# Batched cross-attention with residual, then a feed-forward layer with routed low-rank experts

A Trainium2 kernel in raw Bass, and a series of changes to it. Each change is traced through the code, then its result is given.

The kernel runs one batch element at a time, a first one, a `Fori` of middle ones and a last one, and then a feed-forward stage over `CH` column blocks. The sync engine moves data by DMA; the tensor engine computes scores, transposes and products; the scalar engine makes the high parts, exponentials and normalisations; the vector engine makes the low parts, statistics and residuals; the GPSIMD engine makes reciprocal roots, staging and gating. Each fp32 operand is split into a high and a low part, so one product becomes three matmuls. In the batch stages transposes go through the two slots of the PSUM tensor `work`, counted by `filled` and `drained`. Every order between engines and DMAs comes from counted semaphores.

## The inputs

The reference program's inputs, by name, type and shape:

~~~text
x: float32 [8, 224, 2048]
ctx_4096: float32 [8, 750, 2048]
L0_ffn_base_w: float32 [2048, 2048]
L0_ffn_base_b: float32 [2048]
L0_ffn_A: float32 [64, 2048]
L0_ffn_B: float32 [16, 2048, 64]
L0_ffn_router_w: float32 [16, 2048]
~~~

## The kernel

This version passes the check below. Parts that the changes do not touch are left out, as marked.

~~~python
import math
from contextlib import ExitStack
import concourse.bass as bass
from concourse import mybir
ALU = mybir.AluOpType
ACT = mybir.ActivationFunctionType
AX = mybir.AxisListType
F32 = mybir.dt.float32
F32R = mybir.dt.float32r
P = 128
BANK = 512
EPS = 1e-5
TOP_EPS = 1e-6
SCALING = 0.5
STATS = 6
def as_f32(ap):
    return ap.bitcast(F32)
def at_least(eng, sem, value):
    if isinstance(value, int) and value <= 0:
        return
    eng.wait_ge(sem, value)
ROUTE = 22
HN_AT = 2
LN1_AT = (4, 6)
QT_AT = (8, 10, 12, 14)
GT_AT = (18, 20)
NEXT_AT = (21, 22)
FIRST_W_AT = (22, 23)
SPLIT_G_AT = 14
ROUTE_EXP_AT = 7
ROUTE_AT = {6: (0, 2), 8: (2, 5), 9: (5, 8), 10: (8, 11), 12: (11, 14), 13: (14, 17), 14: (17, 20), 15: (20, ROUTE)}
def build_identity(pool, ident, sem):
    pool.memset(ident[:, :], 0.0).then_inc(sem, 1)
    pool.wait_ge(sem, 1)
    pool.affine_select(out=ident[:, :], in_=ident[:, :], compare_op=ALU.not_equal, fill=1.0, base=0,
                       pattern=[[-1, P]], channel_multiplier=1).then_inc(sem, 1)
def xattn_ffn_kernel(nc, x, ctx, W, bias, Bw, ctxT, arT, out):
    NB, LQ, D = x.shape
    LK = ctx.shape[1]
    E, R = Bw.shape[0], Bw.shape[2]
    QT = LQ // 2
    NQ = 2
    KD = D // P
    NT = -(-LK // P)
    FULL = LK // P
    REST = LK - FULL * P
    CH = D // BANK
    RE = R + E
    G = R * E
    KG = G // P
    LOGITS = 16
    assert LQ == NQ * QT and D == CH * BANK and RE <= P and G % P == 0
    T = NB * LQ
    TT = T // P
    KB = KG
    KW = W.shape[1] // P
    K = KB + KW
    NC = D // BANK
    OT = BANK // P
    PK = 4
    NP = K // PK
    BP = KB // PK
    RING = 3
    XP = KW // 4
    EP = PK * P // R
    WB = 2
    assert T % P == 0 and TT % 2 == 0 and NP % RING == 0 and K % WB == 0 and D == W.shape[0]
    x2_d = nc.dram_tensor("x2_scratch", [T, D], F32).ap()
    xT_d = nc.dram_tensor("xT_scratch", [P, KD, T], F32).ap()
    gT_d = nc.dram_tensor("gT_scratch", [P, KG, T], F32).ap()
# ... lines 71 to 73 left out
    NX = KD // 4
    NG = KG // 4
    def group(name, n):
        return [(name, i) for i in range(n)]
    CP = 2
    NPC = KD // CP
    LR = 4
    HR = 2
    X2T_BEFORE = (NPC - 3, NPC - 2, NPC - 1)
    BEFORE = group("x2T", NX)
    HID_EARLY = KD - 7
    OLD = [("hid", 0), ("hN", 0)]
    JOBS = {
# ... lines 87 to 92 left out
    BY_ACT = ("qT", "x2T", "eT")
    TIMES = {"pre": 1, "first": 1, "mid": NB - 2, "last": 1, "tail": 1}
# ... lines 95 to 106 left out
    def job_no(stage, b, name, n=0):
        return number(stage, b, (name, n), {j[0] for jobs in JOBS.values() for j in jobs})
    def act_no(stage, b, name, n=0):
        return number(stage, b, (name, n), BY_ACT)
    def slot_of(stage, name, n=0):
        return JOBS[stage].index((name, n)) % 2
    with ExitStack() as stack:
        def sb(name, shape, dt=F32, of=stack):
            return of.enter_context(nc.sbuf_tensor(name, shape, dt))
        def sb_in(name, shape, of):
            low = sb(name + "_l", shape, F32R, of)
            size = 4 * math.prod(shape[1:])
            return low, nc.alloc_sbuf_tensor_at(name + "_in", shape, F32, offset=nc.sbuf_base - size)
        def sem(name):
            return stack.enter_context(nc.semaphore(name))
# ... lines 122 to 143 left out
        NR = 4
# ... lines 145 to 176 left out
        def a_block(par, k):
            if k < KB:
                return ag_h[par][:, k, :], ag_l[par][:, k, :]
            return ax_h[par][:, k - KB, :], ax_l[par][:, k - KB, :]
        scores = stack.enter_context(nc.psum_tensor("scores", [P, NQ, 2 * BANK], F32))
        work = stack.enter_context(nc.psum_tensor("work", [P, 2, 2 * BANK], F32))
        def place(stage, name, n=0):
            if stage == "pre" and n >= 2:
                return scores[:, n - 2, :]
            return work[:, slot_of(stage, name, n), :]
        CUT = LK - 2 * P
        S_OFF = BANK - CUT
# ... lines 189 to 194 left out
        FIRST_W = 4
        def w_bank(c, k):
            if isinstance(c, int) and c == 0 and k < FIRST_W:
                return work[:, k // 2, (k % 2) * BANK:(k % 2 + 1) * BANK]
            return wT[:, k % WB, :]
# ... lines 200 to 252 left out
        out_stored = [sem(f"out_stored{i}") for i in range(2)]
        def score_done(eng, b, j):
            if j < NPC - 1:
                eng.wait_ge(score_step, b * (NPC - 1) + j + 1)
            else:
                eng.wait_ge(scores_done, b * NQ + NQ)
        def rows_of(t):
            return P if t < FULL else REST
        LOADS = [OT if p < BP else 1 for p in range(NP)]
        def piece_count(c, p):
            mine = [j for j in range(NP) if j % RING == p % RING]
            total = 16 * sum(LOADS[j] for j in mine)
            return c * total + 16 * sum(LOADS[j] for j in mine if j <= p)
        def load_piece(eng, c, p):
# ... lines 267 to 277 left out
        OVER_NT_AT = 14
        GT_TAIL_AT = 18
        FIRST_G_AT, FIRST_X_AT = 16, (21, 22, 23, 23)
        SECOND_G_AT, SECOND_X_AT = 5, (7, 9, 11, 12)
        block = stack.enter_context(nc.Block())
        @block.sync
        def _(sp):
            def load_raw(b, c):
                cols = slice(c * BANK, (c + 1) * BANK)
                sp.dma_start(raw_in[:, 0:FULL, cols],
                             ctx[b, 0:FULL * P, cols].rearrange("(t p) d -> p t d", p=P)).then_inc(raw_loaded[c], 16)
                sp.dma_start(raw_in[0:REST, FULL, cols], ctx[b, FULL * P:LK, cols]).then_inc(raw_loaded[c], 16)
            def load_ctxT(b, j):
                sp.dma_start(ctxT_in[:, j % LR, :, :], ctxT[b, j]).then_inc(ctx_loaded[j % LR], 16)
            def one(b, stage):
                last = stage == "last"
                if not last:
                    if stage == "first":
                        sp.wait_ge(filled, job_no("pre", 0, "qT", NX - 1) + 1)
                    else:
                        sp.wait_ge(filled, job_no("mid", b, "x2T", 0))
                    sp.dma_start(xn[:, :, :], x_v[b + 1]).then_inc(xn_loaded, 16)
                for j in range(LR, NPC):
                    score_done(sp, b, j - LR)
                    load_ctxT(b, j)
                if stage != "first":
                    sp.wait_ge(filled, job_no(stage, b, "x2T", NX - 1) + 1)
                sp.dma_start(x2[:, :, :], x_v[b]).then_inc(xres_loaded, 16)
                if not last:
                    for j in range(LR):
                        score_done(sp, b, NPC - LR + j)
                        load_ctxT(b + 1, j)
                for c in range(CH):
                    if not last:
                        sp.wait_ge(val_used, b * (CH * NT) + (c + 1) * NT)
                        load_raw(b + 1, c)
                    if last and c == 0:
                        sp.wait_ge(filled, job_no(stage, b, "eT", NQ - 1) + 1)
                        sp.wait_ge(xT_stored, (NB - 2) * 16)
                        sp.wait_ge(gT_stored, (NB - 2) * 16)
                        load_tile(0, 0)
                    if stage != "first" and c == 0:
                        store_xT(b - 1)
                done = 0
                if last:
                    done = (CH - 1) * BANK
                    sp.wait_ge(x2_done, b * (NQ * CH) + NQ * (CH - 1))
                    sp.dma_start(x2_v[b][:, :, 0:done], x2[:, :, 0:done]).then_inc(x2_stored, 16)
                if stage != "first":
                    store_gT(b - 1, drained_gT=job_no(stage, b, "gT", NG - 1) + 1)
                sp.wait_ge(x2_done, (b + 1) * (NQ * CH))
                sp.dma_start(x2_v[b][:, :, done:D], x2[:, :, done:D]).then_inc(x2_stored, 16)
            def store_xT(b):
                sp.wait_ge(xT_staged, (b + 1) * NX)
                sp.dma_start(xT_d[:, :, bass.ds(b * LQ, LQ)], xT_st[:, :, :]).then_inc(xT_stored, 16)
            def store_gT(b, drained_gT):
                sp.wait_ge(drained, drained_gT)
                sp.dma_start(gT_d[:, :, bass.ds(b * LQ, LQ)], gT_st[:, :, :]).then_inc(gT_stored, 16)
            def load_tile(c, t):
                g = c * TT + t
                at_least(sp, ag_low, g)
                sp.dma_start(a_raw[:, 0:KB, :], gT_d[:, :, bass.ds(t * P, P)]).then_inc(ag_loaded, 16)
                at_least(sp, ax_low, g * XP)
                sp.dma_start(a_raw[:, KB:K, :], xT_d[:, :, bass.ds(t * P, P)]).then_inc(ax_loaded, 16)
            def load_res(c, t, par, half):
                at_least(sp, out_stored[par], half * 16)
                sp.dma_start(res[:, par, :], x2_d[bass.ds(t * P, P), bass.ds(c * BANK, BANK)]).then_inc(
                    res_loaded[par], 16)
            def load_bias(c):
                at_least(sp, res_ready, c * TT)
                sp.dma_start(bias_b[:, :], bias[bass.ds(c * BANK, BANK)].unsqueeze(0).to_broadcast([P, BANK])
                             ).then_inc(bias_loaded, 16)
            def next_piece(c, p):
                sp.wait_ge(w_filled, c * K + (p + 1) * PK)
                if p + RING < NP:
                    load_piece(sp, c, p + RING)
                else:
                    load_piece(sp, c + 1, p + RING - NP)
            def pair(c, i):
                for par in range(2):
                    load_tile(c, i * 2 + par)
                    load_res(c, i * 2 + par, par, c * (TT // 2) + i)
# ... lines 360 to 369 left out
                    pair(c, i)
            for c in range(CH):
                cols = slice(c * BANK, (c + 1) * BANK)
                sp.dma_start(xn[:, :, cols], x_v[0][:, :, cols]).then_inc(x_first[c], 16)
            for j in range(LR):
                load_ctxT(0, j)
            for c in range(CH):
                load_raw(0, c)
            sp.dma_start(ar_in[:, :, :], arT).then_inc(ar_loaded, 16)
            one(0, "first")
            with sp.Fori(1, NB - 1) as b:
                one(b, "mid")
            one(NB - 1, "last")
            load_piece(sp, 0, RING - 1)
# ... lines 384 to 394 left out
            store_gT(NB - 1, drained_gT=job_no("tail", NB, "gT", NG - 1) + 1)
            sp.wait_ge(xT_stored, NB * 16)
            sp.wait_ge(gT_stored, NB * 16)
            with sp.Fori(2, TT // 2) as i:
                pair(0, i)
# ... lines 400 to 403 left out
        def _(pe):
            def take(no):
                at_least(pe, drained, no - 1)
            def scores_of(b, stage):
# ... lines 408 to 418 left out
                for j in range(NPC - 1):
                    if stage != "first" and j in X2T_BEFORE:
                        x2T_of(stage, b, b - 1, x2, (X2T_BEFORE.index(j),))
                    pe.wait_ge(ctx_ready, b * NPC + j + 1)
                    for k in range(CP * j, CP * j + CP):
                        for q in reversed(range(NQ)):
                            if stage != "first" and k == 0:
                                pe.wait_ge(x2_done, b * (NQ * CH) - q * NQ)
                            last = products(k, q)
                    last.then_inc(score_step, 1)
                if stage != "first":
                    x2T_of(stage, b, b - 1, x2, (X2T_BEFORE.index(NPC - 1),))
                pe.wait_ge(ctx_ready, b * NPC + NPC)
                for q in range(NQ):
                    for k in range(KD - CP, KD):
                        last = products(k, q)
                    last.then_inc(scores_done, 1)
            def transpose_rows(stage, b, name, src, n):
                if stage != "pre":
                    take(job_no(stage, b, name, n))
                for i in range(4):
                    k = 4 * n + i
                    for q in range(NQ):
                        at = (i // 2) * BANK + (i % 2) * LQ + q * QT
                        last = pe.transpose(place(stage, name, n)[:, at:at + QT],
                                            src[:, q, k * P:(k + 1) * P], ident[0:QT, 0:QT])
                last.then_inc(filled, 1)
            def hidden_of(stage, b, lo=0, hi=KD):
                if stage == "tail":
# ... lines 448 to 453 left out
                for k in range(lo, hi):
                    if k % 4 == 0:
                        pe.wait_ge(drained, job_no(stage, b, "x2T", k // 4) + 1)
                    pe.matmul(out, ar_h[:, k, :], nT_h[:, k, :], start=(k == 0), stop=False)
                    pe.matmul(out, ar_h[:, k, :], nT_l[:, k, :], start=False, stop=False)
                    last = pe.matmul(out, ar_l[:, k, :], nT_h[:, k, :], start=False, stop=(k == KD - 1))
                if hi == KD:
                    last.then_inc(filled, 1)
            def x2T_of(stage, b, of, src, groups=range(NX)):
                pe.wait_ge(ln2_done, (of + 1) * NQ)
                for n in groups:
                    transpose_rows(stage, b, "x2T", src, n)
            def hidden_back(stage, b):
                take(job_no(stage, b, "hN"))
                pe.wait_ge(drained, job_no(stage, b, "hid") + 1)
                slot = slot_of(stage, "hN")
                for q in range(NQ):
                    last = pe.transpose(work[0:QT, slot, q * RE:(q + 1) * RE],
                                        hT[:, q * QT:(q + 1) * QT], ident[0:RE, 0:RE])
                last.then_inc(filled, 1)
            def exps_T(stage, b):
                for q in range(NQ):
# ... lines 476 to 478 left out
                    for t in range(NT):
                        at = (t // 3) * BANK + (t % 3) * QT
                        last = pe.transpose(work[:, slot, at:at + QT],
                                            prob[:, q, t * P:(t + 1) * P], ident[0:QT, 0:QT])
                    last.then_inc(filled, 1)
            def outputs_of(stage, b):
                pe.wait_ge(drained, job_no(stage, b, "eT", NQ - 1) + 1)
                for e in range(CH * NT):
                    c, t = e // NT, e % NT
# ... lines 488 to 498 left out
                        transpose_rows(stage, b, "qT", xn, QT_AT.index(e))
                    if t == 0 and c >= 2:
                        pe.wait_ge(x2_done, b * (NQ * CH) + NQ * (c - 1))
                    pe.wait_ge(val_ready, b * (CH * NT) + e + 1)
                    for q in range(NQ):
                        out = scores[0:QT, (c + 1) % 2, q * BANK:(q + 1) * BANK]
                        rows = rows_of(t)
                        eh, el = eT_h[0:rows, q, t, :], eT_l[0:rows, q, t, :]
                        vh, vl = val_h[0:rows, e % NR, :], raw[0:rows, t, c * BANK:(c + 1) * BANK]
                        pe.matmul(out, eh, vh, start=(t == 0), stop=False)
                        pe.matmul(out, eh, vl, start=False, stop=False)
                        last = pe.matmul(out, el, vh, start=False, stop=(t == NT - 1))
                    last.then_inc(val_used, 1)
            def one(b, stage):
                scores_of(b, stage)
                if stage != "first":
                    x2T_of(stage, b, b - 1, x2, (NX - 1,))
                    hidden_of(stage, b, 0, HID_EARLY)
                exps_T(stage, b)
                if stage != "first":
                    hidden_of(stage, b, HID_EARLY, KD)
                outputs_of(stage, b)
            def gated_tail():
                pe.wait_ge(gated_done, NB * NQ)
                for n in range(NG):
                    transpose_rows("tail", NB, "gT", gated, n)
            def transpose_weights(c, k):
# ... lines 526 to 528 left out
                if isinstance(c, int) and c == 0 and k < FIRST_W:
                    pe.wait_ge(drained, job_no("last", NB - 1, "gT", k // 2) + 1)
                elif isinstance(c, int) and c == 0 and k < FIRST_W + WB:
                    pe.wait_ge(x2_done, NB * NQ * CH)
                else:
                    pe.wait_ge(w_ready, c * K + k - WB + 1)
# ... lines 535 to 538 left out
            def start_tile(g):
                if isinstance(g, int) and g < 2:
                    pe.wait_ge(x2_done, (NB - 1) * (NQ * CH) + NQ * (CH - 1))
                else:
                    pe.wait_ge(out_ready, g - 1)
                pe.wait_ge(ag_low, g + 1)
# ... lines 545 to 554 left out
            def tile(g, par):
                start_tile(g)
                for k in range(K):
                    block_products(g, k, par)
# ... lines 559 to 592 left out
            def x2T_last(n):
                for q in range(NQ):
                    pe.wait_ge(ln2_last[q], n + 1)
                transpose_rows("tail", NB, "x2T", x2, n)
# ... lines 597 to 608 left out
        def _(act):
            def high(stage, b, name, n, out, cols, width):
                act.wait_ge(filled, job_no(stage, b, name, n) + 1)
                src = place(stage, name, n).rearrange("p (k c) -> p k c", k=cols)[:, :, 0:width]
                act.activation(out, src, ACT.Copy).then_inc(high_done, 1)
            def ctx_high(b, j):
                if j >= HR:
                    score_done(act, b, j - HR)
                act.wait_ge(ctx_loaded[j % LR], (b * (NPC // LR) + j // LR + 1) * 16)
                act.activation(ctxT_h[j % HR][:, :, :], ctxT_in[:, j % LR, :, :],
                               ACT.Copy).then_inc(ctx_high_done, 1)
            def four_blocks(tile, n):
                return tile[:, 4 * n:4 * n + 4, :].rearrange("p (k i) c -> p k (i c)", k=2)
            def quarter(tile, i, rstd, bias, sem_done):
                cols = slice(i * BANK, (i + 1) * BANK)
                act.activation(tile[:, 0, cols], tile[:, 0, cols], ACT.Identity, bias=bias[:, 0:1],
                               scale=rstd[:, 0:1]).then_inc(sem_done, 1)
            def normalise(out, tile, q, rstd, bias, sem_done):
                act.activation(out[:, q, :], tile[:, q, :], ACT.Identity, bias=bias[:, q:q + 1],
                               scale=rstd[:, q:q + 1]).then_inc(sem_done, 1)
            def value_high(b, e):
                at_least(act, val_used, b * (CH * NT) + e - NR + 1)
                c, t = e // NT, e % NT
                if t == 0:
                    act.wait_ge(raw_loaded[c], b * 32 + 32)
                rows = rows_of(t)
                act.activation(val_h[0:rows, e % NR, :], raw_in[0:rows, t, c * BANK:(c + 1) * BANK],
                               ACT.Copy).then_inc(val_high, 1)
            def exponentials(b, q):
                act.wait_ge(max_ready, b * NQ + q + 1)
                act.activation(prob[:, q, 0:LK], all_scores(q), ACT.Exp, bias=nmax[:, q:q + 1],
                               scale=1.0, accum_out=rsum[:, q:q + 1]).then_inc(exp_done, 1)
            def routing_exp(of):
                act.wait_ge(route, of * ROUTE + 2)
                act.activation(t16[1][:, :, :], t16[0][:, :, :], ACT.Exp).then_inc(rexp_done, 1)
            def one(b, stage):
                for j in range(0 if stage == "first" else HR, NPC):
                    ctx_high(b, j)
                    if stage != "first" and j in (3, 4):
                        if j == 3:
                            act.wait_ge(bias2, b)
                            act.wait_ge(x2_stored, b * 16)
                        normalise(x2, x2, j - 3, rs2, nb2, ln2_done)
                    if stage == "first" and j == 3:
                        act.wait_ge(ar_loaded, 16)
                        act.activation(ar_h[:, :, :], ar_in[:, :, :], ACT.Copy).then_inc(ar_high, 1)
                    if stage != "first" and j >= NPC - 2:
                        n = j - (NPC - 2)
                        high(stage, b, "x2T", n, four_blocks(nT_h, n), 2, 2 * LQ)
                    if j in (2, 4, 5, 6):
                        value_high(b, (2, 4, 5, 6).index(j))
                if stage != "first":
                    high(stage, b, "x2T", 2, four_blocks(nT_h, 2), 2, 2 * LQ)
                exponentials(b, 0)
                if stage != "first":
                    high(stage, b, "x2T", NX - 1, four_blocks(nT_h, NX - 1), 2, 2 * LQ)
                exponentials(b, 1)
                for q in range(NQ):
                    high(stage, b, "eT", q, eT_h[:, q, :, :].rearrange("p (k i) c -> p k (i c)", k=2), 2, 3 * QT)
                if stage == "last":
                    for p in range(RING - 1):
                        load_piece(act, 0, p)
                for e in range(NR, CH * NT):
                    value_high(b, e)
                    if stage == "last" and e == SPLIT_G_AT:
                        split_g(0, 0)
                    if stage != "last" and e in LN1_AT:
                        if e == LN1_AT[0]:
                            act.wait_ge(bias1, b + 2)
                        normalise(xn, xn, LN1_AT.index(e), rs1, nb1, ln1_done)
                    if stage != "first" and e == ROUTE_EXP_AT:
                        routing_exp(b - 1)
                    if stage != "last" and e - 3 in QT_AT:
                        n = QT_AT.index(e - 3)
                        if stage == "mid" and n == 0:
                            act.wait_ge(xT_staged, b * NX)
                        high(stage, b, "qT", n, four_blocks(nT_h, n), 2, 2 * LQ)
                if stage != "last":
                    for j in range(HR):
                        if j == 0:
                            act.wait_ge(scores_done, b * NQ + NQ)
                        ctx_high(b + 1, j)
            def weight_high(c, k):
                act.wait_ge(w_filled, c * K + k + 1)
                act.activation(w_hl[:, k, 0, :], w_bank(c, k), ACT.Copy).then_inc(w_high, 1)
            def split_g(g, par):
                act.wait_ge(ag_loaded, g * 16 + 16)
                act.activation(ag_h[par][:, :, :], a_raw[:, 0:KB, :], ACT.Copy).then_inc(ag_high, 1)
            def split_x(g, par, parts=range(XP)):
                act.wait_ge(ax_loaded, g * 16 + 16)
                for i in parts:
                    part = slice(4 * i, 4 * i + 4)
                    act.activation(ax_h[par][:, part, :], a_raw[:, KB:K, :][:, part, :],
                                   ACT.Copy).then_inc(ax_high, 1)
            def split_high(g, par):
                if not (isinstance(g, int) and g < 2):
                    act.wait_ge(tile_done, g - 1)
                split_g(g, par)
                split_x(g, par)
            def store(c, t, par):
                act.wait_ge(out_ready, c * TT + t + 1)
                act.dma_start(out[bass.ds(t * P, P), bass.ds(c * BANK, BANK)], res[:, par, :]).then_inc(
                    out_stored[par], 16)
            def store_last(c):
                store(c - 1, TT - 1, 1)
# ... lines 714 to 740 left out
            with act.Fori(1, NB - 1) as b:
                one(b, "mid")
            one(NB - 1, "last")
            def normalise_last(i):
                if i == 0:
                    act.wait_ge(bias2, NB)
                    act.wait_ge(x2_stored, (NB + 1) * 16)
                quarter(x2, i, rs2, nb2, ln2_last[0])
            def x2T_last(n):
                high("tail", NB, "x2T", n, four_blocks(nT_h, n), 2, 2 * LQ)
            def over_nT():
                act.wait_ge(xT_staged, NB * NX)
            def first_x(parts):
                act.wait_ge(xT_stored, NB * 16)
                split_x(1, 1, parts)
            def hooks_of(c):
                def second_g():
                    act.wait_ge(tile_done, c * TT)
                    split_g(c * TT + 1, 1)
# ... lines 760 to 762 left out
                return hooks
            act.wait_ge(val_ready, NB * CH * NT)
            for k in range(FIRST_W):
                weight_high(0, k)
            act.wait_ge(val_used, NB * CH * NT)
            split_x(0, 0)
            hooks = {OVER_NT_AT: over_nT, K: lambda: routing_exp(NB - 1), FIRST_G_AT: lambda: split_g(1, 1)}
# ... lines 770 to 783 left out
        def _(dve):
            def low(stage, b, name, n, high_part, low_part, cols, width):
                dve.wait_ge(high_done, act_no(stage, b, name, n) + 1)
                src = place(stage, name, n).rearrange("p (k c) -> p k c", k=cols)[:, :, 0:width]
                dve.tensor_tensor(low_part, src, as_f32(high_part), ALU.subtract).then_inc(drained, 1)
            def ctx_low(b, j):
                dve.wait_ge(ctx_high_done, b * NPC + j + 1)
                dve.tensor_tensor(ctxT_l[:, j % LR, :, :], ctxT_in[:, j % LR, :, :],
                                  as_f32(ctxT_h[j % HR][:, :, :]), ALU.subtract).then_inc(ctx_ready, 1)
            def four_blocks(tile, n):
                return tile[:, 4 * n:4 * n + 4, :].rearrange("p (k i) c -> p k (i c)", k=2)
            def value_low(b, e):
                c, t = e // NT, e % NT
                dve.wait_ge(val_high, b * (CH * NT) + e + 1)
                cols = slice(c * BANK, (c + 1) * BANK)
                rows = rows_of(t)
                dve.tensor_tensor(raw[0:rows, t, cols], raw_in[0:rows, t, cols], as_f32(val_h[0:rows, e % NR, :]), ALU.subtract).then_inc(val_ready, 1)
            def stats(tile, st, sem_stat, i):
                q, c = i // CH, i % CH
                dve.bn_stats(st[:, q, c, :], tile[:, q, c * BANK:(c + 1) * BANK]).then_inc(sem_stat, 1)
            def aggregate(st, mv, sem_aggr):
                for q in range(NQ):
                    dve.bn_aggr(mv[:, q, :], st[:, q, :, :].rearrange("p c s -> p (c s)")).then_inc(sem_aggr, 1)
            def variance(mv, ve, sem_aggr, sem_var, n):
                dve.wait_ge(sem_aggr, n * NQ + NQ)
                dve.tensor_scalar(ve[:, :], mv[:, :, 1], EPS, None, ALU.add).then_inc(sem_var, 1)
            def shift(mv, rs, nb, sem_rstd, sem_bias, n):
                dve.wait_ge(sem_rstd, n + 1)
                dve.scalar_tensor_tensor(nb[:, :], mv[:, :, 0], -1.0, rs[:, :], ALU.mult,
                                         ALU.mult).then_inc(sem_bias, 1)
            def row_max(b):
                for q in range(NQ):
                    dve.wait_ge(scores_done, b * NQ + q + 1)
                    dve.reduce_max(nmax[:, q:q + 1], all_scores(q), AX.X,
                                   negate=True).then_inc(max_ready, 1)
            def residual(b, c):
                if c == 0:
# ... lines 821 to 823 left out
                    dve.wait_ge(rinv_ready, b + 1)
                dve.wait_ge(val_used, b * (CH * NT) + (c + 1) * NT)
                for q in range(NQ):
                    cols = slice(c * BANK, (c + 1) * BANK)
                    dve.scalar_tensor_tensor(x2[:, q, cols], scores[0:QT, (c + 1) % 2, q * BANK:(q + 1) * BANK],
                                             rinv[:, q:q + 1], x2[:, q, cols], ALU.mult,
                                             ALU.add).then_inc(x2_done, 1)
            def hidden_out(stage, b):
                dve.wait_ge(filled, job_no(stage, b, "hid") + 1)
                dve.tensor_copy(hT[:, :], hid_place(stage)).then_inc(drained, 1)
            def hidden_back(stage, b):
                dve.wait_ge(filled, job_no(stage, b, "hN") + 1)
                dve.tensor_copy(hn[:, :, :].rearrange("p q r -> p (q r)"),
                                work[0:QT, slot_of(stage, "hN"), 0:NQ * RE]).then_inc(drained, 1)
            def wide(v):
                return v.unsqueeze(2).to_broadcast([QT, NQ, E])
# ... lines 840 to 869 left out
            def run_route(stage, b, of, lo, hi):
                steps = route_steps(stage, b, of)
                assert len(steps) == ROUTE
                for n in range(lo, hi):
                    if n == 0:
                        dve.wait_ge(drained, job_no(stage, b, "hN") + 1)
                    else:
                        dve.wait_ge(route, of * ROUTE + n)
# ... lines 878 to 880 left out
            def gated_T(stage, b, of, n):
                if n == 0:
                    at_least(dve, gT_stored, of * 16)
                dve.wait_ge(filled, job_no(stage, b, "gT", n) + 1)
                src = work[:, slot_of(stage, "gT", n), :].rearrange("p (k c) -> p k c", k=2)[:, :, 0:2 * LQ]
                dve.tensor_copy(four_blocks(gT_st, n), src).then_inc(drained, 1)
            def one(b, stage):
                old, new = stage != "first", stage != "last"
                x2T_low = lambda n: low(stage, b, "x2T", n, four_blocks(nT_h, n), four_blocks(nT_l, n), 2, 2 * LQ)
                for j in range(NPC):
                    if j >= HR or stage == "first":
                        ctx_low(b, j)
                    if old and j < 2:
                        if j == 0:
                            dve.wait_ge(x2_done, b * (NQ * CH))
                        for i in range(4 * j, 4 * j + 4):
                            stats(x2, st2, stat2, i)
                        if j == 1:
                            dve.wait_ge(stat2, b * (NQ * CH))
                    if old and j == 2:
                        aggregate(st2, mv2, aggr2)
                        variance(mv2, ve2, aggr2, var2, b - 1)
                    if old and j == 3:
                        shift(mv2, rs2, nb2, rstd2, bias2, b - 1)
                    if stage == "first" and j == 3:
                        dve.wait_ge(ar_high, 1)
                        dve.tensor_tensor(ar_l[:, :, :], ar_in[:, :, :], as_f32(ar_h[:, :, :]),
                                          ALU.subtract).then_inc(ar_ready, 1)
                    if new and j in (3, 4):
                        if j == 3:
                            dve.wait_ge(xn_loaded, b * 16 + 16)
                        for i in range(4 * (j - 3), 4 * (j - 3) + 4):
                            stats(xn, st1, stat1, i)
                        if j == 4:
                            dve.wait_ge(stat1, b * (NQ * CH) + 2 * NQ * CH)
                    if new and j == 5:
                        aggregate(st1, mv1, aggr1)
                        variance(mv1, ve1, aggr1, var1, b + 1)
                    if new and j == 6:
                        shift(mv1, rs1, nb1, rstd1, bias1, b + 1)
                    if old and j >= NPC - 2:
                        x2T_low(j - (NPC - 2))
                    if j >= NPC - 2:
                        value_low(b, 2 * (j - (NPC - 2)))
                        value_low(b, 2 * (j - (NPC - 2)) + 1)
                if old:
# ... lines 927 to 932 left out
                    low(stage, b, "eT", q, three(eT_h), three(eT_l), 2, 3 * QT)
                if old:
                    hidden_out(stage, b)
                for e in range(NR, CH * NT):
                    value_low(b, e)
                    c, t = e // NT, e % NT
                    if old and e == HN_AT + 3:
                        hidden_back(stage, b)
                    if old and e in ROUTE_AT:
                        run_route(stage, b, b - 1, *ROUTE_AT[e])
                    if new and e - 3 in QT_AT:
                        n = QT_AT.index(e - 3)
                        low(stage, b, "qT", n, four_blocks(nT_h, n), four_blocks(nT_l, n), 2, 2 * LQ)
# ... lines 946 to 949 left out
                    if not new and c >= 1 and t in (4, 5):
                        if t == 4:
                            dve.wait_ge(x2_done, b * (NQ * CH) + c * NQ)
                        stats(x2, st2, stat2, (t - 4) * CH + c - 1)
                if not new:
# ... lines 955 to 960 left out
            def weight_low(c, k):
                dve.wait_ge(w_high, c * K + k + 1)
                dve.tensor_tensor(w_hl[:, k, 1, :], w_bank(c, k), as_f32(w_hl[:, k, 0, :]),
                                  ALU.subtract).then_inc(w_ready, 1)
            def split_low(g, par, parts=range(XP)):
                for i in parts:
                    dve.wait_ge(ax_high, g * XP + i + 1)
                    part = slice(4 * i, 4 * i + 4)
                    dve.tensor_tensor(ax_l[par][:, part, :], a_raw[:, KB:K, :][:, part, :],
                                      as_f32(ax_h[par][:, part, :]), ALU.subtract).then_inc(ax_low, 1)
            def finish(g, par):
                dve.wait_ge(res_ready, g + 1)
                dve.wait_ge(tile_done, g + 1)
                dve.tensor_tensor(res[:, par, :], acc[:, par, :], res[:, par, :], ALU.add).then_inc(out_ready, 1)
# ... lines 975 to 994 left out
                split_low(g0 + TT - 1, 1)
                finish(g0 + TT - 2, 0)
                if more:
                    split_low(g0 + TT, 0)
                    weight_low(c + 1, 0)
                    weight_low(c + 1, 1)
            dve.memset(prob[:, :, LK:NT * P], 0.0).then_inc(consts_ready, 1)
            for e in range(E):
                dve.memset(rank[:, e:e + 1], float(E - e)).then_inc(consts_ready, 1)
            for c in range(CH):
                dve.wait_ge(x_first[c], 16)
                for q in range(NQ):
                    stats(xn, st1, stat1, q * CH + c)
            dve.wait_ge(stat1, NQ * CH)
            aggregate(st1, mv1, aggr1)
            variance(mv1, ve1, aggr1, var1, 0)
            shift(mv1, rs1, nb1, rstd1, bias1, 0)
            dve.wait_ge(bias1, 1)
            for i in range(CH):
                cols = slice(i * BANK, (i + 1) * BANK)
                dve.tensor_scalar(xn[:, 0, cols], xn[:, 0, cols], rs1[:, 0:1], nb1[:, 0:1], ALU.mult,
                                  ALU.add).then_inc(ln1_first[0], 1)
            for n in range(NX):
                low("pre", 0, "qT", n, four_blocks(nT_h, n), four_blocks(nT_l, n), 2, 2 * LQ)
            dve.wait_ge(consts_ready, 1 + E)
            one(0, "first")
            with dve.Fori(1, NB - 1) as b:
                one(b, "mid")
            one(NB - 1, "last")
            def last_stats():
                dve.wait_ge(x2_done, NB * NQ * CH)
                for q in range(NQ):
                    stats(x2, st2, stat2, q * CH + CH - 1)
# ... lines 1028 to 1030 left out
            def x2T_last(n):
                low("tail", NB, "x2T", n, four_blocks(nT_h, n), four_blocks(nT_l, n), 2, 2 * LQ)
# ... lines 1033 to 1043 left out
                def part(i=i, before=hooks.get(SPLIT_AT + i)):
                    if before:
                        before()
                    split_low(0, 0, (i,))
# ... lines 1048 to 1051 left out
            def hooks_of(c):
                hooks = {0: lambda: finish(c * TT - 1, 1)}
                for i, at in enumerate(SECOND_X_AT):
                    hooks[at] = lambda i=i: split_low(c * TT + 1, 1, (i,))
                return hooks
# ... lines 1057 to 1061 left out
        def _(pool):
            def reciprocal_root(ve, rs, sem_var, sem_rstd, n):
                pool.wait_ge(sem_var, n + 1)
                pool.tensor_tensor(rs[:, :], ve[:, :], mhalf[:, :], ALU.pow).then_inc(sem_rstd, 1)
            def normalise_second(tile, rstd, bias, sem_done):
                for i in range(CH):
                    cols = slice(i * BANK, (i + 1) * BANK)
                    pool.tensor_scalar(tile[:, 1, cols], tile[:, 1, cols], rstd[:, 1:2], bias[:, 1:2], ALU.mult,
                                       ALU.add).then_inc(sem_done, 1)
            def stage_xT(stage, b, of):
                if not (isinstance(of, int) and of == 0):
                    at_least(pool, xT_stored, of * 16)
                for n in range(NX):
                    pool.wait_ge(drained, job_no(stage, b, "x2T", n) + 1)
                    cut = slice(4 * n, 4 * n + 4)
                    pool.tensor_tensor(xT_st[:, cut, :], as_f32(nT_h[:, cut, :]), as_f32(nT_l[:, cut, :]),
                                       ALU.add).then_inc(xT_staged, 1)
            def gate(of):
                pool.wait_ge(route, of * ROUTE + ROUTE)
                for q in range(NQ):
                    pool.tensor_tensor(gated[:, q, :].rearrange("p (e r) -> p e r", e=E),
                                       t16[1][:, q, :].unsqueeze(2).to_broadcast([QT, E, R]),
                                       hn[:, q, 0:R].unsqueeze(1).to_broadcast([QT, E, R]),
                                       ALU.mult).then_inc(gated_done, 1)
            def split_low(g, par):
                pool.wait_ge(ag_high, g + 1)
                pool.tensor_tensor(ag_l[par][:, :, :], a_raw[:, 0:KB, :], as_f32(ag_h[par][:, :, :]),
                                   ALU.subtract).then_inc(ag_low, 1)
            def add_bias(c, g, par, half):
                pool.wait_ge(bias_loaded, c * 16 + 16)
                pool.wait_ge(res_loaded[par], half * 16 + 16)
                pool.tensor_tensor(res[:, par, :], res[:, par, :], bias_b[:, :], ALU.add).then_inc(res_ready, 1)
            def tile(c, g, par, half):
                split_low(g, par)
                add_bias(c, g, par, half)
            def pair(c, i):
                for par in range(2):
                    tile(c, c * TT + i * 2 + par, par, c * (TT // 2) + i)
            build_identity(pool, ident, ident_ready)
            pool.memset(mhalf[:, :], -0.5).then_inc(ident_ready, 1)
            pool.wait_ge(ident_ready, 3)
            reciprocal_root(ve1, rs1, var1, rstd1, 0)
            pool.wait_ge(bias1, 1)
            normalise_second(xn, rs1, nb1, ln1_first[1])
            reciprocal_root(ve1, rs1, var1, rstd1, 1)
            with pool.Fori(1, NB - 1) as b:
                reciprocal_root(ve2, rs2, var2, rstd2, b - 1)
                reciprocal_root(ve1, rs1, var1, rstd1, b + 1)
                stage_xT("mid", b, b - 1)
                gate(b - 1)
            reciprocal_root(ve2, rs2, var2, rstd2, NB - 2)
            stage_xT("last", NB - 1, NB - 2)
            gate(NB - 2)
            split_low(0, 0)
            reciprocal_root(ve2, rs2, var2, rstd2, NB - 1)
            pool.wait_ge(x2_stored, (NB + 1) * 16)
            pool.wait_ge(bias2, NB)
            normalise_second(x2, rs2, nb2, ln2_last[1])
            stage_xT("tail", NB, NB - 1)
            add_bias(0, 0, 0, 0)
            split_low(1, 1)
            gate(NB - 1)
# ... lines 1124 to 1129 left out
_INS = ["x", "ctx_4096", "L0_ffn_base_w", "L0_ffn_base_b", "L0_ffn_B"]
_OUTS = [((8, 224, 2048), "float32")]
def kernel(**inputs):
# ... lines 1133 to 1144 left out
    for name, a in laid.items():
        a = _np.ascontiguousarray(a)
        arrays[f"in_{name}_dram"] = a
        args.append(nc.dram_tensor(f"in_{name}_dram", a.shape, _mybir.dt.from_np(a.dtype), kind="ExternalInput").ap())
    for i, (shape, dtype) in enumerate(_OUTS):
        dt = _mybir.dt.from_np(_np.dtype(dtype))
        args.append(nc.dram_tensor(f"out_{i}_dram", shape, dt, kind="ExternalOutput").ap())
# ... lines 1152 to 1156 left out
~~~

## The check

Each version is built for the chip and then run in the instruction-level simulator with its race detector on. The run must end, and the outputs must be finite and agree with the reference within bounds. A version can fail by a data race (a PSUM bank conflict among them), a semaphore race, a deadlock, NaN or inf, wrong values, a read of memory that it has not written, or a refusal by the build. The simulator fills memory that was never written with NaN and refuses most reads of bytes that still belong to an earlier tile.

## Change 1, to the kernel above

~~~diff
--- before.py
+++ after.py
@@ -256,8 +256,8 @@
                 eng.wait_ge(score_step, b * (NPC - 1) + j + 1)
             else:
                 eng.wait_ge(scores_done, b * NQ + NQ)
-        def rows_of(t):
-            return P if t < FULL else REST
+        def ring(j):
+            return j % LR
         LOADS = [OT if p < BP else 1 for p in range(NP)]
         def piece_count(c, p):
             mine = [j for j in range(NP) if j % RING == p % RING]
@@ -373,6 +373,7 @@
                 sp.dma_start(xn[:, :, cols], x_v[0][:, :, cols]).then_inc(x_first[c], 16)
             for j in range(LR):
                 load_ctxT(0, j)
+            sp.wait_ge(consts_ready, 1)
             for c in range(CH):
                 load_raw(0, c)
             sp.dma_start(ar_in[:, :, :], arT).then_inc(ar_loaded, 16)
@@ -502,9 +503,8 @@
                     pe.wait_ge(val_ready, b * (CH * NT) + e + 1)
                     for q in range(NQ):
                         out = scores[0:QT, (c + 1) % 2, q * BANK:(q + 1) * BANK]
-                        rows = rows_of(t)
-                        eh, el = eT_h[0:rows, q, t, :], eT_l[0:rows, q, t, :]
-                        vh, vl = val_h[0:rows, e % NR, :], raw[0:rows, t, c * BANK:(c + 1) * BANK]
+                        eh, el = eT_h[:, q, t, :], eT_l[:, q, t, :]
+                        vh, vl = val_h[:, e % NR, :], raw[:, t, c * BANK:(c + 1) * BANK]
                         pe.matmul(out, eh, vh, start=(t == 0), stop=False)
                         pe.matmul(out, eh, vl, start=False, stop=False)
                         last = pe.matmul(out, el, vh, start=False, stop=(t == NT - 1))
@@ -631,8 +631,7 @@
                 c, t = e // NT, e % NT
                 if t == 0:
                     act.wait_ge(raw_loaded[c], b * 32 + 32)
-                rows = rows_of(t)
-                act.activation(val_h[0:rows, e % NR, :], raw_in[0:rows, t, c * BANK:(c + 1) * BANK],
+                act.activation(val_h[:, e % NR, :], raw_in[:, t, c * BANK:(c + 1) * BANK],
                                ACT.Copy).then_inc(val_high, 1)
             def exponentials(b, q):
                 act.wait_ge(max_ready, b * NQ + q + 1)
@@ -796,8 +795,7 @@
                 c, t = e // NT, e % NT
                 dve.wait_ge(val_high, b * (CH * NT) + e + 1)
                 cols = slice(c * BANK, (c + 1) * BANK)
-                rows = rows_of(t)
-                dve.tensor_tensor(raw[0:rows, t, cols], raw_in[0:rows, t, cols], as_f32(val_h[0:rows, e % NR, :]), ALU.subtract).then_inc(val_ready, 1)
+                dve.tensor_tensor(raw[:, t, cols], raw_in[:, t, cols], as_f32(val_h[:, e % NR, :]), ALU.subtract).then_inc(val_ready, 1)
             def stats(tile, st, sem_stat, i):
                 q, c = i // CH, i % CH
                 dve.bn_stats(st[:, q, c, :], tile[:, q, c * BANK:(c + 1) * BANK]).then_inc(sem_stat, 1)
@@ -897,10 +895,9 @@
                             stats(x2, st2, stat2, i)
                         if j == 1:
                             dve.wait_ge(stat2, b * (NQ * CH))
+                            aggregate(st2, mv2, aggr2)
+                            variance(mv2, ve2, aggr2, var2, b - 1)
                     if old and j == 2:
-                        aggregate(st2, mv2, aggr2)
-                        variance(mv2, ve2, aggr2, var2, b - 1)
-                    if old and j == 3:
                         shift(mv2, rs2, nb2, rstd2, bias2, b - 1)
                     if stage == "first" and j == 3:
                         dve.wait_ge(ar_high, 1)
@@ -998,6 +995,7 @@
                     split_low(g0 + TT, 0)
                     weight_low(c + 1, 0)
                     weight_low(c + 1, 1)
+            dve.memset(raw_in[96:P, FULL, :], 0.0).then_inc(consts_ready, 1)
             dve.memset(prob[:, :, LK:NT * P], 0.0).then_inc(consts_ready, 1)
             for e in range(E):
                 dve.memset(rank[:, e:e + 1], float(E - e)).then_inc(consts_ready, 1)
@@ -1016,7 +1014,7 @@
                                   ALU.add).then_inc(ln1_first[0], 1)
             for n in range(NX):
                 low("pre", 0, "qT", n, four_blocks(nT_h, n), four_blocks(nT_l, n), 2, 2 * LQ)
-            dve.wait_ge(consts_ready, 1 + E)
+            dve.wait_ge(consts_ready, 2 + E)
             one(0, "first")
             with dve.Fori(1, NB - 1) as b:
                 one(b, "mid")
~~~

The change drops `rows_of`, so the value path uses all `P` partitions of the last row tile, zeroes `raw_in[96:P, FULL, :]` at startup with adjusted `consts_ready` waits, and moves the `st2` aggregation and `shift` one step earlier. Two things are to be checked: whether partitions `REST` to `P` of `raw_in`, `raw`, `eT_h` and `eT_l` hold zeros in every batch, and whether `load_raw` is ordered after the memset.

`sb_in` allocates `name + "_l"` and then places `name + "_in"` at `nc.sbuf_base - size`, on the same bytes. The call is not printed, but `raw` and `raw_in` are such a pair by their names and use: `load_raw(b + 1, c)` waits on `val_used`, which counts the reads of `raw`. The memset fills partitions 96 to 127 of `raw_in` once. In batch 0 `value_low` now writes `raw[:, t, cols]` on all 128 partitions, so at `t = FULL` partitions `REST` to 127 pass to `raw`.

In tile `FULL`, `load_raw(1, c)` rewrites only `raw_in[0:REST, FULL, cols]`. In batch 1 `value_high` at e = 5 reads `raw_in[:, t, c * BANK:(c + 1) * BANK]`, whose upper partitions still belong to `raw`, and the simulator refuses that read. On a chip those bytes would be zero, since 0 minus 0 was stored there, and the matching `eT_h` and `eT_l` rows come from the zeroed `prob[:, :, LK:NT * P]`; only the simulator's rule is broken.

The memset gives `consts_ready` its first increment, and `sp.wait_ge(consts_ready, 1)` precedes `load_raw(0, c)`. That place holds, but it orders only the startup load and leaves batch 1's read as it is.

Verdict: it reads memory that it has not written, or goes out of bounds.

Result: the version read memory that it had not written, or went out of bounds.

~~~text
RuntimeError: Attempt to read data for sbuf tensor raw_in_50 (id: 54) accessed memory that's potentially conflicting with
  - raw_l (line 115, 
~~~

## Change 2, to the kernel above

~~~diff
--- before.py
+++ after.py
@@ -373,6 +373,7 @@
                 sp.dma_start(xn[:, :, cols], x_v[0][:, :, cols]).then_inc(x_first[c], 16)
             for j in range(LR):
                 load_ctxT(0, j)
+            sp.wait_ge(consts_ready, 1)
             for c in range(CH):
                 load_raw(0, c)
             sp.dma_start(ar_in[:, :, :], arT).then_inc(ar_loaded, 16)
@@ -897,10 +898,9 @@
                             stats(x2, st2, stat2, i)
                         if j == 1:
                             dve.wait_ge(stat2, b * (NQ * CH))
+                            aggregate(st2, mv2, aggr2)
+                            variance(mv2, ve2, aggr2, var2, b - 1)
                     if old and j == 2:
-                        aggregate(st2, mv2, aggr2)
-                        variance(mv2, ve2, aggr2, var2, b - 1)
-                    if old and j == 3:
                         shift(mv2, rs2, nb2, rstd2, bias2, b - 1)
                     if stage == "first" and j == 3:
                         dve.wait_ge(ar_high, 1)
@@ -998,6 +998,7 @@
                     split_low(g0 + TT, 0)
                     weight_low(c + 1, 0)
                     weight_low(c + 1, 1)
+            dve.memset(raw_in[96:P, FULL, :], 0.0).then_inc(consts_ready, 1)
             dve.memset(prob[:, :, LK:NT * P], 0.0).then_inc(consts_ready, 1)
             for e in range(E):
                 dve.memset(rank[:, e:e + 1], float(E - e)).then_inc(consts_ready, 1)
@@ -1016,7 +1017,7 @@
                                   ALU.add).then_inc(ln1_first[0], 1)
             for n in range(NX):
                 low("pre", 0, "qT", n, four_blocks(nT_h, n), four_blocks(nT_l, n), 2, 2 * LQ)
-            dve.wait_ge(consts_ready, 1 + E)
+            dve.wait_ge(consts_ready, 2 + E)
             one(0, "first")
             with dve.Fori(1, NB - 1) as b:
                 one(b, "mid")
~~~

The change zeroes `raw_in[96:P, FULL, :]` at startup, makes `sp` wait on `consts_ready` before `load_raw`, raises the vector engine's own wait to `2 + E`, and moves the `st2` aggregation and `shift` one step earlier. Two things are to be checked: whether `consts_ready` at 1 implies that the `raw_in` memset has finished, and whether `aggregate` and `shift` still follow completion of the statistics and `rstd2` they read.

The `raw_in` memset is the vector engine's first instruction; the `prob` and `rank` memsets follow it on the same queue. The Trainium skill's PSUM page says that this queue is strict FIFO and that an engine-attached increment fires on completion. So `consts_ready` at 1 means that the `raw_in` memset has finished. The memset waits for nothing, so the sync engine's new wait ends. Increments total 1 + 1 + `E`, which `dve.wait_ge(consts_ready, 2 + E)` meets exactly.

In batch b the steps j = 0 and 1 issue 8 `stats` on `x2`, and `dve.wait_ge(stat2, b * (NQ * CH))` waits for all 8b before `aggregate`. `variance` then waits for `aggr2` at 2b, the two increments per batch, and releases `var2`. The GPSIMD engine's `reciprocal_root(ve2, rs2, var2, rstd2, b - 1)` heads its loop body and raises `rstd2` to b. `shift` at j = 2 waits for that b. The GPSIMD work ahead of it belongs to batch b - 1 or before, including, for b above 1, `gate(b - 2)`, whose routing the vector engine has already issued. The `shift` therefore gets its input.

Verdict: it passes the check.

Result: the version passed the check.

## Change 3, on top of change 2

~~~diff
--- before.py
+++ after.py
@@ -373,7 +373,6 @@
                 sp.dma_start(xn[:, :, cols], x_v[0][:, :, cols]).then_inc(x_first[c], 16)
             for j in range(LR):
                 load_ctxT(0, j)
-            sp.wait_ge(consts_ready, 1)
             for c in range(CH):
                 load_raw(0, c)
             sp.dma_start(ar_in[:, :, :], arT).then_inc(ar_loaded, 16)
@@ -998,7 +997,6 @@
                     split_low(g0 + TT, 0)
                     weight_low(c + 1, 0)
                     weight_low(c + 1, 1)
-            dve.memset(raw_in[96:P, FULL, :], 0.0).then_inc(consts_ready, 1)
             dve.memset(prob[:, :, LK:NT * P], 0.0).then_inc(consts_ready, 1)
             for e in range(E):
                 dve.memset(rank[:, e:e + 1], float(E - e)).then_inc(consts_ready, 1)
@@ -1017,7 +1015,7 @@
                                   ALU.add).then_inc(ln1_first[0], 1)
             for n in range(NX):
                 low("pre", 0, "qT", n, four_blocks(nT_h, n), four_blocks(nT_l, n), 2, 2 * LQ)
-            dve.wait_ge(consts_ready, 2 + E)
+            dve.wait_ge(consts_ready, 1 + E)
             one(0, "first")
             with dve.Fori(1, NB - 1) as b:
                 one(b, "mid")
~~~

The change removes the startup memset of `raw_in[96:P, FULL, :]` and the `sp` wait on `consts_ready`, and lowers the vector engine's `consts_ready` wait to `1 + E`. Two things are to be checked: whether every read of `raw_in` and `raw` in tile `FULL` stays within partitions `0:REST`, and whether `1 + E` equals the increments left from the `prob` and `rank` memsets.

`rows_of(t)` returns `REST` at `t = FULL`. `value_high` reads `raw_in[0:rows, t, c * BANK:(c + 1) * BANK]` and writes `val_h[0:rows, e % NR, :]`. `value_low` reads those same row ranges and writes `raw[0:rows, t, cols]`. The matmuls take `eT_h[0:rows, q, t, :]`, `eT_l[0:rows, q, t, :]`, `val_h[0:rows, e % NR, :]` and `raw[0:rows, t, c * BANK:(c + 1) * BANK]`.

In each batch `load_raw` fills `raw_in[0:REST, FULL, cols]` and raises `raw_loaded[c]` by 32 over its two DMAs, and `value_high` waits for `b * 32 + 32`. Every row read in that tile is thus a loaded row, and the zeroed partitions from `REST` up had no reader. With the memset gone, the startup `load_raw(0, c)` has no earlier writer of `raw_in` to wait for.

The increments of `consts_ready` left are 1 from the `prob` memset and one from each of the `E` passes of the `rank` loop. They total `1 + E`, the value now awaited, so the wait ends and still covers every one of these memsets.

Verdict: it passes the check.

Result: the version passed the check.
